# A change to a kernel

A Trainium2 kernel in Tile. Each change is traced through the code before it is run; then its result is given, and at the end why.

## The inputs

From the reference program:

~~~python
kernel_name = 'mk_hybrid_d1_jaxref_r8_484a71'
~~~

The reference program's inputs, by name, type and shape:

~~~text
L0_attn_a_x: float32 [4, 256, 512]
L0_attn_a_w_attn: float32 [1536, 512]
L0_attn_a_w_proj: float32 [512, 512]
L0_attn_a_adapter_wte: float32 [10, 512]
L0_attn_a_gating: float32 [1]
L0_attn_b_in_proj_w: float32 [18560, 512]
L0_attn_b_conv_w: float32 [10240, 1, 4]
L0_attn_b_conv_b: float32 [10240]
L0_attn_b_dt_bias: float32 [128]
L0_attn_b_A_log: float32 [128]
L0_attn_b_D: float32 [128]
L0_attn_b_norm_w: float32 [8192]
L0_attn_b_out_w: float32 [512, 8192]
L0_ffn_weight: float32 [512, 512]
L0_ffn_bias: float32 [512]
L0_ffn_centroids: float32 [64, 512]
L0_ffn_assignments: int32 [512]
~~~

## The kernel

This version passes the check below. Parts that the changes do not touch are left out, as marked.

~~~python
from contextlib import ExitStack
import numpy as np
import concourse.bass as bass
import concourse.tile as tile
from concourse import mybir
from concourse._compat import with_exitstack
F32 = mybir.dt.float32
F32R = mybir.dt.float32r
BF16 = mybir.dt.bfloat16
I32 = mybir.dt.int32
U32 = mybir.dt.uint32
AF = mybir.ActivationFunctionType
ALU = mybir.AluOpType
AX = mybir.AxisListType
PSUM = bass.MemoryType.PSUM
DRAM = bass.MemoryType.DRAM
P = 128
B, L, C = 4, 256, 512
NT = B * L
TT = NT // P
KC = C // P
NH, HD = 32, 16
NA = 10
# ... lines 24 to 27 left out
NCL = 64
FH = (NCL + C) // 2
# ... lines 30 to 69 left out
):
    nc = tc.nc
    load = nc.sync.dma_start
# ... lines 73 to 81 left out
    stat = ctx.enter_context(tc.tile_pool(name="stat", bufs=4))
    def split(hl, v, engine=nc.vector):
        nc.scalar.copy(hl[0], v)
        engine.tensor_tensor(hl[1], v, hl[0].bitcast(F32), ALU.subtract)
    def mm3(o, ls, rs, first=True, last=True):
        n = len(ls)
        for k in range(n):
            (lh, ll), (rh, rl) = ls[k], rs[k]
            nc.tensor.matmul(o, lh, rh, start=(first and k == 0), stop=False)
            nc.tensor.matmul(o, lh, rl, start=False, stop=False)
            nc.tensor.matmul(o, ll, rh, start=False, stop=(last and k == n - 1))
# ... lines 93 to 95 left out
    def primed(func):
        r = stat.tile([P, 6], F32, name="primed", tag="st")[:, 0:1]
        tc.keep_in_program_order(nc.scalar.activation(r, ones[:, 0:1], func))
    class Norm:
        def __init__(self, name):
            self.mv = keep.tile([P, TT, 2], F32, name=f"{name}mv")
            self.rstd = keep.tile([P, TT], F32, name=f"{name}rs")
        def stats(self, t, pin=lambda ins: ins):
            st = stat.tile([P, 6], F32, name="st", tag="st")
            pin(nc.vector.bn_stats(st, x[:, t, :]))
            pin(nc.vector.bn_aggr(self.mv[:, t, :], st))
        def root(self, a, b):
            r = self.rstd[:, a:b]
            ins = nc.scalar.activation(r, self.mv[:, a:b, 1], AF.Sqrt, bias=eps)
            nc.vector.reciprocal(r, r)
            return ins.ins
# ... lines 112 to 115 left out
        def scale_there(self, t, xn):
            nc.scalar.activation(
                xn, x[:, t, :], AF.Identity, bias=self.mv[:, t, 1:2], scale=self.rstd[:, t : t + 1]
            )
        def scale(self, t, xn):
            nc.vector.tensor_scalar(
                xn, x[:, t, :], self.mv[:, t, 0:1], self.rstd[:, t : t + 1],
                ALU.subtract, ALU.mult,
            )
        def turn(self, xn, tr, xs):
            for k in range(KC):
                nc.tensor.transpose(tr[:, k, :], xn[:, k * P : (k + 1) * P], ident)
            split(xs, tr)
        def turned(self, t, xn, tr, xs):
            self.scale(t, xn)
            self.turn(xn, tr, xs)
    class Feed:
        def __init__(self, name, w1, p2):
            self.norm = Norm(name)
            self.name, self.p2 = name, p2
            t = lambda n, s, d=F32: w1.tile(s, d, name=f"{name}{n}")
            self.bias = t("b", [P, C])
            load(self.bias, ffb.to_broadcast([P, C]))
            idx = t("i", [NCL, 1])
            load(idx, cst[:NCL, COLS["idx"][0] : COLS["idx"][1]])
            asg_i = t("a", [NCL, C], I32)
            load(asg_i, asg.to_broadcast([NCL, C]))
# ... lines 143 to 155 stand in the diff
            for j, o in enumerate(halves):
                mm3(o, [[v[:, k, :] for v in xs] for k in range(KC)],
                    [[v[:, k, j, :] for v in self.w] for k in range(KC)])
            small = lambda n, w: p2.tile([P, w], F32, name=f"{self.name}{n}", tag=f"f{n}")
            nm = small("nm", 1)
            nc.vector.tensor_reduce(nm, pa[:, :NCL], AX.X, ALU.max, negate=True)
            nc.vector.tensor_scalar(nm, nm, 10.0, None, ALU.mult)
            e, se = small("e", NCL), small("se", 1)
            nc.scalar.activation(e, pa[:, :NCL], AF.Exp, bias=nm, scale=10.0, accum_out=se)
            nc.vector.reciprocal(se, se)
            hit, sel = small("hit", NCL), small("sel", 1)
            nc.vector.tensor_scalar(hit, e, se, 0.01, ALU.mult, ALU.is_gt)
            nc.vector.tensor_reduce(sel, hit, AX.X, ALU.max)
            nc.vector.tensor_tensor(self.hits, self.hits, hit, ALU.max)
            new = self.new[:, t, :]
            m = FH - NCL
            nc.vector.tensor_tensor(new[:, :m], pa[:, NCL:], self.bias[:, :m], ALU.add)
            nc.vector.tensor_tensor(new[:, m:], pb, self.bias[:, m:], ALU.add)
            nc.vector.scalar_tensor_tensor(new, new, sel, x[:, t, :], ALU.mult, ALU.add)
        def select(self, cnt, rows):
            nc.tensor.matmul(cnt, self.hits, ones, start=True, stop=True)
            csel = self.p2.tile([NCL, P], BF16, name=f"{self.name}c", tag="fc")
# ... lines 178 to 182 left out
    def attention(later):
        with ExitStack() as es:
# ... lines 185 to 187 left out
            p1 = pool("a1", 1)
            p2 = pool("a2", 2)
            p3 = pool("a3", 3)
            ps = pool("a_m", 3, space=PSUM)
            ps_s = pool("a_s", 4, space=PSUM)
            ps_y = pool("a_y", 1, space=PSUM)
            acon = w1.tile([P, NCOL_ATTN - NCOL_KEEP], F32, name="acon")
            col = lambda name: acon[:, COLS[name][0] - NCOL_KEEP : COLS[name][1] - NCOL_KEEP]
            rot = col("rot").rearrange("p (c f s d) -> p c f s d", c=2, f=2, s=2)
            identb = w1.tile([P, P], BF16, name="identb")
            negb = w1.tile([P, P], BF16, name="negb")
# ... lines 199 to 207 stand in the diff
            def normed(norm, t):
                xn = p1.tile([P, C], F32, name="axn", tag="axn")
                tr = ps.tile([P, KC, P], F32, name="tr", tag="m")
                xs = [p2.tile([P, KC, P], F32R, name=f"axs{j}", tag=f"axs{j}") for j in range(2)]
                norm.turned(t, xn, tr, xs)
                return xs
            def projected(xs, w, where):
                pq = where[0].tile([P, C], F32, name="pq", tag=where[1])
                mm3(pq, [[v[:, k, :] for v in xs] for k in range(KC)],
                    [[v[:, k, :] for v in w] for k in range(KC)])
                return pq
            def rotated(pq, c, f, name):
# ... lines 220 to 223 left out
                t1 = p2.tile([P, NH, HD], F32, name="t1", tag="t1")
                nc.vector.tensor_tensor(t1, pv, cos, ALU.mult)
                t2 = p1.tile([P, NH, HD], F32, name="t2", tag="t2")
# ... lines 227 to 229 left out
                r = p2.tile([P, NH, HD], F32, name=name, tag=name)
                nc.gpsimd.tensor_tensor(r, t1, t2, ALU.add)
                return r
            NS = 2
            stacks = [[w1.tile([P, 8, 4, HD], F32R, name=f"st{f}{i}") for i in range(NS)] for f in range(2)]
# ... lines 235 to 238 left out
            HI = (slice(0, 2), slice(0, 3, 2))
            LO = (2, 1)
            def stacked(src, f, n=P):
                st = stacks[f][turn_at[f] % NS]
                turn_at[f] += 1
                v = src.unsqueeze(2)
                nc.scalar.copy(st[:n, :, HI[f], :], v.to_broadcast([n, 8, 2, HD]))
                nc.gpsimd.tensor_tensor(
                    st[:n, :, LO[f], :], src, st[:n, :, 0, :].bitcast(F32), ALU.subtract
                )
                return st.rearrange("p h s d -> p (h s d)")
            wte_s = p1.tile([P, 2, C], F32, name="wte_s", tag="ya")
            wte_s = wte_s.rearrange("p c f -> p (c f)")[:, : KC * 80].rearrange("p (k a) -> p k a", k=KC)
            wt = [p1.tile([P, KC, 80], F32R, name=f"wt{j}") for j in range(2)]
            AW = 8 * NA
            akbd = w1.tile([P, 17 * AW], F32R, name="akbd")
            nc.gpsimd.memset(akbd.bitcast(F32), 0.0)
            def adapter_weights():
                pk = ps.tile([80, C], F32, name="pk", tag="m")
                mm3(pk, [[v[:, k, :] for v in wt] for k in range(KC)],
                    [[v[:, k, :] for v in wk_s] for k in range(KC)])
                ak = p2.tile([80, NH, HD], F32, name="ak", tag="t1")
# ... lines 261 to 266 left out
            def adapter_keys(ak):
                for q in range(4):
                    s = stacked(ak[:20, q * 8 : q * 8 + 8, :], 1, 20)
                    tr = ps.tile([P, 4, 2 * NA], F32, name="tra", tag="m")
                    for j in range(4):
                        nc.tensor.transpose(tr[:, j, :], s[:20, j * P : (j + 1) * P].bitcast(F32), ident[:20, :20])
                    o = akbd[:, 4 * q * AW : (4 * q + 5) * AW].rearrange("p (j w) -> p j w", j=4)
                    nc.scalar.copy(o[:, :, : 2 * NA], tr)
            avbd = w1.tile([80, 4, P], F32, name="avbd")
            def adapter_values():
                pv = ps.tile([80, C], F32, name="pv", tag="m")
                mm3(pv, [[v[:, k, :] for v in wt] for k in range(KC)],
                    [[v[:, k, :] for v in wv_s] for k in range(KC)])
                nc.vector.tensor_tensor(
                    avbd,
                    pv.rearrange("p (s c) -> p s c", s=4),
                    col("bdv")[:80].unsqueeze(1).to_broadcast([80, 4, P]),
                    ALU.mult,
                )
            vs = [w1.tile([P, 2, C + HD], F32, name=f"av{i}") for i in range(2)]
            for v in vs:
                nc.gpsimd.memset(v[:, :, C:], 0.0)
# ... lines 289 to 295 stand in the diff
                    qk[b, c, f] = rotated(projected(xs[c], w, where), c, f, f"r{f}{c}")
                yield "turn", r
                xs.append(normed(norm, 2 * b))
                yield "long", r + 1
                made(0, 0)
                yield "turn", r + 1
                xs.append(normed(norm, 2 * b + 1))
                yield "long", r + 2
                made(0, 1)
                yield "long", r + 3
# ... lines 306 to 311 stand in the diff
            def pieces(b, q, f):
                st = [stacked(qk[b, c, f][:, q * 8 : q * 8 + 8, :], f) for c in range(2)]
                yield
                o = p2.tile([P, 4, L], F32R, name=f"pc{f}", tag=f"pc{f}")
                for c in range(2):
                    tr = ps.tile([P, 4, P], F32R, name="trp", tag="m")
                    for j in range(4):
                        nc.tensor.transpose(tr[:, j, :], st[c][:, j * P : (j + 1) * P], con)
                    cs = slice(c * P, (c + 1) * P)
                    nc.scalar.copy(o[:, :, cs], tr) if f else nc.vector.tensor_copy(o[:, :, cs], tr)
                turned_.setdefault((b, q), []).append(o)
                yield
            def adapter_scores(b, q):
                pa = ps.tile([AW, L], F32, name="pa", tag="m")
                for j in range(4):
                    n = (4 * q + j) * AW
                    nc.tensor.matmul(
                        pa, akbd[:, n : n + AW], turned_[b, q][0][:, j, :], start=(j == 0), stop=(j == 3)
                    )
                sa = p2.tile([AW, 4, P], F32, name="sa", tag="paT").rearrange("p s i -> p (s i)")[:, :L]
                nc.scalar.copy(sa, pa)
                yield
                tr = ps.tile([P, 2, AW], F32, name="tra", tag="m")
                for c in range(2):
                    nc.tensor.transpose(tr[:, c, :], sa[:, c * P : (c + 1) * P], ident[:AW, :AW])
                nc.scalar.copy(
                    state[b]["as"][:, :, q * 8 : q * 8 + 8, :].rearrange("p c h a -> p c (h a)"), tr
                )
            state = {}
            def begin(b):
                state[b] = {
                    "as": p1.tile([P, 2, NH, NA], F32, name="as"),
                    "rs": p2.tile([P, 2, NH], F32, name="rs"),
                    "y": p1.tile([P, 2, C], F32, name="y"),
                    "ya": p1.tile([P, 2, C], F32, name="ya", tag="ya"),
                    "yT": [p1.tile([P, KC, L], F32R, name=f"yT{j}") for j in range(2)],
                }
            def scores(b, u):
                qT, kT = turned_[b, u // 2]
                rs = state[b]["rs"]
                es_ = [p2.tile([P, 4, (c + 1) * P], F32, name=f"e{c}", tag=f"e{c}") for c in range(2)]
                made = []
                for c in (1, 0):
                    n = (c + 1) * P
                    pair = [ps_s.tile([P, 2, n], F32, name="sc", tag="sc") for _ in range(2)]
                    for j in range(2):
                        blk = (u % 2) * 2 + j
                        for pr in range(2):
                            rows = slice(64 * pr, 64 * pr + 64)
                            nc.tensor.matmul(
                                pair[pr][:, j, :], qT[rows, blk, c * P : (c + 1) * P],
                                kT[rows, blk, :n], start=(j == 0), stop=False,
                            )
                    made += [(c, pr, sc) for pr, sc in enumerate(pair)]
                for c, pr, sc in made:
                    n = (c + 1) * P
                    nc.tensor.matmul(
                        sc[:, :, n - P :], identb, negb.unsqueeze(1).to_broadcast([P, 2, P]),
                        start=False, stop=True,
                    )
                    nm = p3.tile([P, 2], F32, name="nmx", tag="nmx", bufs=4)
                    nc.vector.tensor_reduce(nm, sc, AX.X, ALU.max, negate=True)
                    for j in range(2):
                        h = 4 * u + 2 * j + pr
                        nc.scalar.activation(
                            es_[c][:, 2 * j + pr, :], sc[:, j, :], AF.Exp,
                            bias=nm[:, j : j + 1], accum_out=rs[:, c, h : h + 1],
                        )
                return es_
            def turn(es_):
                e0, e1 = (
                    p2.tile([P, 4, (2 - c) * P], F32, name=f"eT{c}", tag=f"eT{c}") for c in range(2)
                )
                for src, k, dst in (
                    (es_[0], 0, e0[:, :, :P]), (es_[1], 0, e0[:, :, P:]), (es_[1], 1, e1)
                ):
                    pt = ps.tile([P, 4, P], F32, name="ptr", tag="m")
                    for j in range(4):
                        nc.tensor.transpose(pt[:, j, :], src[:, j, k * P : (k + 1) * P], ident)
                    nc.scalar.copy(dst, pt) if k else nc.vector.tensor_copy(dst, pt)
                return e0, e1
            def weigh(b, u, eT):
                v = vs[b % 2]
                py = ps_y.tile([P, L], F32, name="py", tag="py")
                for j in range(4):
                    h = 4 * u + j
                    nc.tensor.matmul(
                        py[32 * j : 32 * j + 32, :], v[:, 0, h * HD : h * HD + 32], eT[0][:, j, :],
                        start=True, stop=False,
                    )
                for j in range(4):
                    h = 4 * u + j
                    nc.tensor.matmul(
                        py[32 * j : 32 * j + 32, P:], v[:, 1, h * HD : h * HD + 32], eT[1][:, j, :],
                        start=False, stop=True,
                    )
                ys = p2.tile([P, L], F32, name="ys")
                nc.scalar.copy(ys, py)
                return ys
            def gathered(b, u, ys):
                tr = ps.tile([P, 2, 4, 32], F32, name="try", tag="m")
                for c in range(2):
                    nc.tensor.transpose(
                        tr[:, c].rearrange("p h d -> p (h d)"), ys[:, c * P : (c + 1) * P], ident
                    )
                st = state[b]
                ry = p2.tile([P, 2, 4], F32, name="ry")
                nc.vector.reciprocal(ry, st["rs"][:, :, 4 * u : 4 * u + 4])
                nc.vector.tensor_tensor(
                    st["y"][:, :, 64 * u : 64 * u + 64].rearrange("p c (h d) -> p c h d", h=4),
                    tr[:, :, :, :HD], ry.unsqueeze(3).to_broadcast([P, 2, 4, HD]), ALU.mult,
                )
            def adapted(b):
                st = state[b]
                sc = st["as"].rearrange("p c h a -> p (c h) a")
                wide = lambda v: v.unsqueeze(2).to_broadcast([P, 2 * NH, NA])
                nm = p1.tile([P, 2 * NH], F32, name="anm")
                nc.vector.tensor_reduce(nm, sc, AX.X, ALU.max, negate=True)
                nc.gpsimd.tensor_tensor(sc, sc, wide(nm), ALU.add)
                nc.scalar.activation(sc, sc, AF.Exp, scale=float(4.0 / np.sqrt(np.float32(C))))
                sa = p1.tile([P, 2 * NH], F32, name="asum")
                nc.vector.tensor_reduce(sa, sc, AX.X, ALU.add)
                nc.vector.reciprocal(sa, sa)
                nc.vector.tensor_scalar(sa, sa, gate_s, None, ALU.mult)
                nc.gpsimd.tensor_tensor(sc, sc, wide(sa), ALU.mult)
                yield "turn", 8 * b + 8
                paTs = []
                for c in range(2):
                    pt = ps.tile([80, 4, P], F32, name="pt", tag="m")
                    for s in range(4):
                        h = c * NH + s * 8
                        nc.tensor.transpose(
                            pt[:, s, :], sc[:, h : h + 8, :].rearrange("p h a -> p (h a)"), ident
                        )
                    paTs.append(p2.tile([80, 4, P], F32, name="paT", tag="paT"))
                    nc.scalar.copy(paTs[c], pt)
                yield "values", 8 * b + 9
                for c in range(2):
                    pa = ps.tile([P, C], F32, name="pya", tag="m")
                    for s in range(4):
                        nc.tensor.matmul(
                            pa[:, s * P : (s + 1) * P], paTs[c][:, s, :], avbd[:, s, :],
                            start=True, stop=True,
                        )
                    nc.scalar.copy(st["ya"][:, c, :], pa)
            def closed(b, ks):
                st = state[b]
                for k in ks:
                    y = st["y"][:, :, k * P : (k + 1) * P]
                    nc.vector.tensor_tensor(y, y, st["ya"][:, :, k * P : (k + 1) * P], ALU.add)
                yield "turn", 0
                for k in ks:
                    y = st["y"][:, :, k * P : (k + 1) * P]
                    tr = ps.tile([P, L], F32, name="try2", tag="m")
# ... lines 466 to 507 stand in the diff
                yield "long", 0
                f.tile(t, xs, [ps.tile([P, FH], F32, name="pd", tag="m") for _ in range(2)])
            xv = x_in.rearrange("(t p) c -> p t c", p=P)
            load(x[:, 0, :], xv[:, 0, :])
            load(x[:, 1, :], xv[:, 1, :])
            cs = p2.tile([P, NH, HD], F32, name="cs", tag="t1").rearrange("p h d -> p (h d)")
            load(cs[:, :P], cst[:, :NCOL_KEEP])
            nc.vector.tensor_copy(con, cs[:, :P])
            warmed(ps.tile([P, C], F32, name="warm", tag="m"), [ones] * 10)
            wpool = inner.enter_context(tc.tile_pool(name="a_p", bufs=1))
            wq_s, wk_s, wv_s = (
                [wpool.tile([P, KC, C], F32R, name=f"{v}{j}") for j in range(2)] for v in ("wq", "wk", "wv")
            )
            for t in range(2):
                norm.stats(t)
            norm.root(0, 2)
            weights(wq_s, wq, "pc0", nc.vector)
            load(acon, cst[:, NCOL_KEEP:NCOL_ATTN])
            weights(wk_s, wk, "pc1", nc.vector)
            weights(wv_s, wv, "pc0", nc.gpsimd)
            load(x[:, 2:TT, :], xv[:, 2:TT, :])
            load(gate_s, gating.to_broadcast([P, 1]))
# ... lines 530 to 542 stand in the diff
                ak = adapter_weights()
                yield "turn", 0
                adapter_keys(ak)
                yield "long", 2
                asides.append(adapter_scores(0, 0))
                next(asides[-1])
# ... lines 549 to 557 stand in the diff
                    nexts.pop(j, None)
                else:
                    nexts[j] = v[0], v[1] if v[1] else i + 1
# ... lines 561 to 566 stand in the diff
                    pass
            part = pieces(0, 1, 0)
# ... lines 569 to 627 stand in the diff
            pool = lambda name, bufs, **kw: es.enter_context(tc.tile_pool(name=name, bufs=bufs, **kw))
            inside = lambda name, bufs, **kw: inner.enter_context(tc.tile_pool(name=name, bufs=bufs, **kw))
            freed = {"reuse_waits": "tile"}
            w0 = pool("m0", 1, **freed)
            nw_s = w0.tile([P, NB], F32, name="nw_s")
            rg_s = [w0.tile([P, TT], F32, name=f"rg{i}") for i in range(2)]
            nc.gpsimd.memset(w0.tile([P, 8], F32, name="fill0"), 0.0)
            po_ = pool("mo", 2, **freed)
            ps = pool("m_m", 2, space=PSUM, **freed)
            w1 = inside("m1", 1, **freed)
# ... lines 638 to 640 left out
            ps_p = es_p.enter_context(tc.tile_pool(name="m_p", bufs=2, space=PSUM, **freed))
            NW = win.shape[0]
            raws, pieces = {}, {}
            xs = [w1.tile([P, KC, NT], F32R, name=f"mx{i}") for i in range(2)]
            def fetch(i):
                if i < NW and i not in raws:
                    raws[i] = pw.tile([P, KC, P], F32, name="wr", tag="wr", bufs=3)
                    load(raws[i], win[i])
            def prepare(i):
                for n in range(i, i + 3):
                    fetch(n)
                if i < NW and i not in pieces:
                    pieces[i] = [pw.tile([P, KC, P], F32R, name=f"w{j}", tag=f"w{j}") for j in range(2)]
                    split(pieces[i], raws.pop(i), nc.gpsimd if i < 5 else nc.vector)
            def project(w, pp, cols):
                mm3(pp[:, cols], [[v[:, k, :] for v in w] for k in range(KC)],
                    [[v[:, k, cols] for v in xs] for k in range(KC)])
            wdt_s = pw.tile([P, KC, P], F32, name="wdt_s", tag="wr", bufs=3)
            load(wdt_s, wdt)
            wd = [pw.tile([P, KC, P], F32R, name=f"wd{i}", tag=f"w{i}") for i in range(2)]
            split(wd, wdt_s, nc.gpsimd)
            tri = w1.tile([P, 3 * P], F32, name="tri")
            load(tri, cst[:, COLS["tri"][0] : COLS["tri"][1]])
            dtb_s = w1.tile([P, 1], F32, name="dtb_s")
            load(dtb_s, dtb)
            a_s = w1.tile([P, 1], F32, name="a_s")
            load(a_s, alog)
# ... lines 668 to 672 left out
            load(cw_s, cw)
            cb_s = w1.tile([P, NB + 2 * G], F32, name="cb_s")
            load(cb_s, cb)
            load(nw_s, nw)
            nc.gpsimd.memset(w1.tile([P, 32], F32, name="fill1"), 0.0)
            dh = w1.tile([P, NB], F32, name="dh")
            load(dh, dskip)
            mnorm = Norm("m")
            feed.select(
                ps.tile([NCL, P], F32, name="cnt", tag="m"),
                ps_y.tile([P, B * L], F32, name="msk", tag="pyy")[:, :C],
            )
            first = [ps_p.tile([P, NT], F32, name="pp", tag="pp") for _ in range(2)]
            xns = {}
            def normalised(p):
# ... lines 688 to 690 left out
                if p < B:
                    for t in (2 * p, 2 * p + 1):
                        tr = ps.tile([P, KC, P], F32, name="tr", tag="m")
# ... lines 694 to 725 left out
            p2 = inside("m2", 2, **freed)
# ... lines 727 to 758 left out
            for half in range(2):
# ... lines 760 to 768 left out
                tr = ps.tile([P, 4, P], F32, name="trd", tag="m")
# ... lines 770 to 777 left out
                tr = ps.tile([P, 2, P], F32, name="trs", tag="m")
# ... lines 779 to 781 left out
                tr = ps.tile([P, 4, P], F32, name="trd", tag="m")
# ... lines 783 to 801 left out
            def scores(bt, ct):
                gm = p2.tile([P, B, 3, P], F32, name="gm", tag="gm")
                for b in range(B):
                    pg = ps.tile([P, 3, P], F32, name="pg", tag="m")
                    k0, k1 = bt[:, b * L : b * L + P], bt[:, b * L + P : (b + 1) * L]
                    q1 = ct[:, b * L + P : (b + 1) * L]
                    nc.tensor.matmul(
                        pg[:, 0:2, :].rearrange("p s i -> p (s i)"), k0, ct[:, b * L : (b + 1) * L],
                        start=True, stop=True,
                    )
                    nc.tensor.matmul(pg[:, 2, :], k1, q1, start=True, stop=True)
                    nc.vector.tensor_tensor(gm[:, b], pg, tri.rearrange("p (s i) -> p s i", s=3), ALU.mult)
                return gm
# ... lines 815 to 838 left out
            def turned(n, x2):
                xd = p2.tile([P, TT, P], F32, name="xd", tag="xd", bufs=1)
                for half in range(2):
                    yield xd
                    hs = slice(half * 4, half * 4 + 4)
                    tr = ps.tile([P, 4, P], F32, name="trx", tag="m")
# ... lines 845 to 895 left out
            def root(sq):
                pq = ps.tile([P, TT], F32, name="pqs", tag="m")
                for t in range(TT):
                    nc.tensor.matmul(
                        pq[:, t : t + 1], sq[:, t * P : (t + 1) * P], ones[:, 0:1], start=True, stop=True
                    )
                rg = rg_s.pop(0)
                rg_s.append(rg)
                nc.scalar.activation(rg, pq, AF.Sqrt, bias=eps, scale=1.0 / (GB * P))
                nc.vector.reciprocal(rg, rg)
                return rg
# ... lines 907 to 916 left out
            def partial(po, g, hl, half):
                ks = range(half * 4, half * 4 + 4)
# ... lines 919 to 953 left out
            for i in range(NB + 1):
# ... lines 955 to 963 left out
                if i < NB:
                    pp = projected("g", i)
                    gt = p2.tile([P, NT], F32, name="gt", tag="gt", bufs=1)
                    nc.scalar.activation(gt, pp, AF.Silu)
                    em = []
                    for h in (2 * i, 2 * i + 1):
                        with tc.issue_after(silus[2]) if i == 0 else ExitStack():
                            em.append(differences(h, rr.pop(h)))
                        if h + 2 < H:
                            rr[h + 2] = rows(h + 2)
                if gi == 0 and i >= GB:
                    todo = [(g - 1, t) for t in range(TT)]
                if gi == 1 and i >= GB:
                    rgs[g - 1] = root(sqs.pop(g - 1))
                if i < NB:
                    turning = turned(i, x2)
                    xd = next(turning)
                    next(turning)
                for _ in range(PER.get(gi, 0)):
                    if recalled:
                        q, t, hl = recalled.pop(0)
                        po = ps.tile([P, C], F32, name="pog", tag="m")
                        for half in range(2):
                            partial(po, q, hl[half], half)
                        scaled(q, t, po)
                if i < NB:
                    for _ in turning:
                        pass
                    if gi == 6 and g + 1 < G:
                        bt = conv(projected("b", g + 1), NB + g + 1, "gb", 3)
                    if gi == 7 and g + 1 < G:
                        ct = conv(projected("c", g + 1), NB + G + g + 1, "gb", 3)
                        gms[g + 1] = scores(bt, ct)
# ... lines 997 to 999 left out
                for _ in range(PER.get(gi + 1, 0) if i < NB else 0):
                    if todo:
                        q, t = todo.pop(0)
                        recalled.append((q, t, [recall(q, t, half) for half in range(2)]))
                if gi >= 6 and g < G:
                    ks = {6: (0, 1, 2, 3), 7: (4, 5, 6, 7)}[gi]
                    wos.setdefault(g, []).extend(out_weights(g, k) for k in ks)
            es_p.close()
            ps_o = pool("m_o", 4, space=PSUM, **freed)
            pos = {}
            def begun(t):
                pos[t] = ps_o.tile([P, C], F32, name="pog", tag="po")
                partial(pos[t], G - 1, recall(G - 1, t, 0), 0)
            for t in range(4):
                begun(t)
            rgs[G - 1] = root(sqs.pop(G - 1))
            es_y.close()
            inner.close()
# ... lines 1018 to 1023 stand in the diff
                where = (ps_o, "po") if t == TT - 1 else (ps_d, "pd")
                feed.tile(
                    t, turned_.pop(t), [where[0].tile([P, FH], F32, name="pd", tag=where[1]) for _ in range(2)]
                )
            for t in range(TT):
                po = pos.pop(t)
                partial(po, G - 1, recall(G - 1, t, 1), 1)
                scaled(G - 1, t, po)
                if t + 4 < TT:
                    begun(t + 4)
                feed.norm.stats(t)
                rooted = feed.norm.root(t, t + 1)
                with tc.issue_after(rooted) if t == TT - 1 else ExitStack():
                    for n in range(*{TT - 2: (0, 0), TT - 1: (t - 2, t)}.get(t, (max(0, t - 1), t))):
                        fed(n)
                xn = f2.tile([P, C], F32, name="gxn", tag="gxn")
                tr = ps.tile([P, KC, P], F32, name="tr", tag="m")
                turned_[t] = [f2.tile([P, KC, P], F32R, name=f"gxs{j}", tag=f"gxs{j}", bufs=3) for j in range(2)]
                feed.norm.turned(t, xn, tr, turned_[t])
            primed(AF.Exp)
            fed(TT - 1)
            feed.select(ps.tile([NCL, P], F32, name="cnt", tag="m"), ps.tile([P, C], F32, name="msk", tag="m"))
            for t in range(TT):
                feed.take(t)
                load(ov[:, t, :], x[:, t, :])
    later = ExitStack()
    mixer(attention(later), later)
def arrange(inputs):
    f = {k[3:]: np.asarray(v) for k, v in inputs.items()}
# ... lines 1053 to 1058 left out
    for n in range(NB):
        order += [NB + n, n]
        g, gi = divmod(n, GB)
        if g + 1 < G and gi == 6:
            order.append(2 * NB + g + 1)
        if g + 1 < G and gi == 7:
            order.append(2 * NB + G + g + 1)
    blocks = wi[: (2 * NB + 2 * G) * P].reshape(-1, P, KC, P)[order]
# ... lines 1067 to 1069 left out
    a = {
# ... lines 1071 to 1076 left out
        "wproj": turned(f["attn_a_w_proj"]),
# ... lines 1078 to 1092 left out
def kernel(**inputs):
# ... lines 1094 to 1097 left out
    for name, a in arrange(inputs).items():
        arrays[f"in_{name}_dram"] = a
        args.append(
            nc.dram_tensor(
# ... lines 1102 to 1104 left out
    args.append(nc.dram_tensor("out_0_dram", (NT, C), F32, kind="ExternalOutput").ap())
# ... lines 1106 to 1109 left out
~~~

## The check

Each version is built for the chip and then run in the instruction-level simulator with its race detector on. The run must end, and the outputs must be finite and agree with the reference within bounds. A version can fail by a data race, a semaphore race, a deadlock, NaN or inf, wrong values, a read of memory that it has not written, or a refusal by the build. The simulator fills memory that was never written with NaN and refuses most reads of bytes that still belong to an earlier tile. Tile gives a tile its slot at its first write; tiles of one tag take their slots in the order in which the code first writes them, while other ready work may be reordered; a deadlock over slots is found when the kernel is built.

## Change 1, to the kernel above

~~~diff
--- before.py
+++ after.py
@@ -143,13 +143,13 @@
             self.onehot = t("o", [NCL, C], BF16)
             nc.vector.tensor_scalar(self.onehot, asg_i, idx, None, ALU.is_equal)
             self.w = [t(f"w{j}", [P, KC, 2, FH], F32R) for j in range(2)]
-            for k in range(KC):
-                r = p2.tile([P, 2, FH], F32, name=f"{name}r", tag="fr")
-                load(r, ffw[:, k])
-                split([v[:, k] for v in self.w], r)
             self.new = t("x", [P, TT, C])
             self.hits = t("h", [P, NCL])
             nc.gpsimd.memset(self.hits, 0.0)
+        def weights(self, k, engine=nc.vector):
+            r = self.p2.tile([P, 2, FH], F32, name=f"{self.name}r", tag="fr")
+            load(r, ffw[:, k])
+            split([v[:, k] for v in self.w], r, engine)
         def tile(self, t, xs, halves):
             p2 = self.p2
             pa, pb = halves
@@ -199,9 +199,9 @@
             gate_s = w1.tile([P, 1], F32, name="gate_s")
             wp_s = [w1.tile([P, KC, C], F32R, name=f"wp{j}") for j in range(2)]
             norm = Norm("a")
-            def weights(w, src, tag, engine):
+            def weights(w, src, tag, engine, pool=p2):
                 for k in range(0, KC, 2):
-                    r = p2.tile([P, 2, C], F32, name="ar", tag=tag)
+                    r = pool.tile([P, 2, C], F32, name="ar", tag=tag)
                     load(r, src[:, k : k + 2, :])
                     for j in range(2):
                         split([v[:, k + j, :] for v in w], r[:, j, :], engine)
@@ -289,7 +289,7 @@
             qk, turned_ = {}, {}
             def prepared(b):
                 where = (ps, "m") if b else (ps_s, "sc")
-                r = 8 * (b - 1)
+                r = 8 * (b - 1) if b else -3
                 xs = []
                 def made(c, f):
                     w = wk_s if f else wq_s
@@ -306,6 +306,7 @@
                 made(1, 0)
                 yield "long", r + 4
                 made(1, 1)
+                where = (ps, "m")
                 for c in range(2):
                     yield "long", r + 5 + c
                     nc.scalar.copy(vs[b % 2][:, c, :C], projected(xs[c], wv_s, where))
@@ -466,42 +467,27 @@
                     for c in range(2):
                         nc.tensor.transpose(tr[:, c * P : (c + 1) * P], y[:, c, :], ident)
                     split([v[:, k, :] for v in st["yT"]], tr)
-                if 3 not in ks:
+                if 3 not in ks or b == B - 1:
                     return
-                st = state.pop(b)
-                pos = []
                 for c in range(2):
-                    if c == 0 or b < B - 1:
-                        yield "long", 8 * b + {B - 1: 0, B - 2: 12}.get(b, 14) + c
-                    pos.append(ps.tile([P, C], F32, name="po", tag="m"))
-                    cs = slice(c * P, (c + 1) * P)
-                    mm3(pos[c], [[v[:, k, cs] for v in st["yT"]] for k in range(KC)],
-                        [[v[:, k, :] for v in wp_s] for k in range(KC)])
-                    if b < B - 1:
-                        finished(b, c, pos[c])
-                if b < B - 1:
-                    return
-                for c, po in enumerate(pos):
-                    finished(b, c, po)
-                for t, xn in late.items():
-                    tr = ps.tile([P, KC, P], F32, name="tr", tag="m")
-                    xs = [p2.tile([P, KC, P], F32R, name=f"axs{j}", tag=f"axs{j}") for j in range(2)]
-                    feed.norm.turn(xn, tr, xs)
-                    late[t] = xs
+                    yield "long", 8 * b + (12 if b == B - 2 else 14) + c
+                    finished(b, c, projected_out(b, c))
+            def projected_out(b, c):
+                po = ps.tile([P, C], F32, name="po", tag="m")
+                cs = slice(c * P, (c + 1) * P)
+                mm3(po, [[v[:, k, cs] for v in state[b]["yT"]] for k in range(KC)],
+                    [[v[:, k, :] for v in wp_s] for k in range(KC)])
+                return po
             def finished(b, c, po):
                 t = 2 * b + c
                 ins = nc.vector.tensor_tensor(x[:, t, :], x[:, t, :], po, ALU.add)
                 if t == TT - 1:
                     tc.keep_in_program_order(ins)
-                if feed is None:
+                if b < B - 2:
                     return
                 feed.norm.stats(t)
-                feed.norm.root(t, t + 1)
-                if b < B - 1:
-                    slow.append(fed(feed, t))
-                else:
-                    late[t] = p2.tile([P, C], F32, name="axn", tag="t1")
-                    feed.norm.scale(t, late[t])
+                if b == B - 1 or c == 1:
+                    feed.norm.root(t if b == B - 1 else t - 1, t + 1)
             def fed(f, t):
                 yield "turn", 0
                 xs = normed(f.norm, t)
@@ -530,13 +516,6 @@
             load(wte_s, wte)
             nc.gpsimd.tensor_copy(identb, ident)
             nc.gpsimd.tensor_copy(negb, col("neg"))
-            for _ in prepared(0):
-                pass
-            for t in range(2, TT):
-                norm.stats(t)
-            norm.root(2, TT)
-            weights(wp_s, wproj, "pc1", nc.gpsimd)
-            jobs, slow = [], []
             def adapter():
                 split(wt, wte_s)
                 yield "long", 0
@@ -549,9 +528,9 @@
                 adapter_values()
             n = B * 8
             es_, eTs, yss = {}, {}, {}
-            feed, late = None, {}
+            feed = None
             asides, nexts = [], {}
-            FEEDS = (25, 26, 27, 29, 31, 32)
+            FEEDS = {28: 0, 29: 1, 31: 2}
             def moved(j, i):
                 v = next(j, None)
                 if v is None:
@@ -561,6 +540,14 @@
             def step(stage, i):
                 for j in [j for j, (s, r) in nexts.items() if s == stage and r <= i]:
                     moved(j, i)
+            first = prepared(0)
+            moved(first, -9)
+            while nexts[first][1] < 2:
+                moved(first, -9)
+            nexts[first] = "long", 0
+            for t in range(2, TT):
+                norm.stats(t)
+            norm.root(2, TT)
             begin(0)
             for f in range(2):
                 for _ in pieces(0, 0, f):
@@ -569,59 +556,94 @@
             next(part)
             moved(adapter(), -1)
             with tc.manual_schedule(engines={nc.tensor.engine}):
-                for i in range(n + 6):
+                for i in range(n):
                     b, u = divmod(i, 8)
-                    if i < n:
-                        if u == 0:
-                            if i:
-                                begin(b)
-                            if b + 1 < B:
-                                moved(prepared(b + 1), i)
-                        es_[i] = scores(b, u)
-                    if i == n - 8:
+                    if u == 0:
+                        if i:
+                            begin(b)
+                        if b + 1 < B:
+                            moved(prepared(b + 1), i)
+                    es_[i] = scores(b, u)
+                    if i in FEEDS:
+                        moved(fed(feed, FEEDS[i]), i - 1)
+                    if i == 3:
+                        weights(wp_s, wproj, "ya", nc.gpsimd, p1)
+                    if u % 2 == 0 and i > 0:
+                        asides.append(adapter_scores(b, u // 2))
+                        next(asides[-1])
+                    step("long", i)
+                    if part:
+                        next(part)
+                    part = None
+                    step("values", i)
+                    if 2 <= i:
+                        yss[i - 2] = weigh(*divmod(i - 2, 8), eTs.pop(i - 2))
+                    if 1 <= i:
+                        eTs[i - 1] = turn(es_.pop(i - 1))
+                    if 3 <= i:
+                        gathered(*divmod(i - 3, 8), yss.pop(i - 3))
+                    while asides:
+                        next(asides.pop(0), 0)
+                    step("turn", i)
+                    if u == 7:
+                        moved(adapted(b), i)
+                    if 3 <= i:
+                        if (i - 3) % 8 == 6:
+                            moved(closed((i - 3) // 8, (0, 1, 2)), i)
+                        if (i - 3) % 8 == 7:
+                            moved(closed((i - 3) // 8, (3,)), i)
+                    b, u = divmod(i + 3, 8)
+                    if b < B:
+                        part = pieces(b, u // 2, (i + 1) % 2)
+                        next(part)
+                    if i == 23:
                         inner.close()
                         feed = Feed("f", *(
                             later.enter_context(
                                 tc.tile_pool(name=f"f{v}", bufs=v, side="right", reuse_waits="tile")
                             ) for v in (1, 2)
                         ))
-                        for t in range(4):
-                            feed.norm.stats(t)
+                    if i in range(23, 27):
+                        feed.weights(i - 23, nc.gpsimd)
+                        feed.norm.stats(i - 23)
+                    if i == 26:
                         feed.norm.root(0, 4)
-                        slow += [fed(feed, t) for t in range(4)]
-                    if i in FEEDS:
-                        moved(slow.pop(0), i - 1)
-                    step("long", i)
-                    if part:
-                        next(part)
-                    part = None
-                    if i < n and u % 2 == 0 and i > 0:
-                        asides.append(adapter_scores(b, u // 2))
-                        next(asides[-1])
-                    step("values", i)
-                    if 2 <= i <= n + 1:
-                        yss[i - 2] = weigh(*divmod(i - 2, 8), eTs.pop(i - 2))
-                    if 1 <= i <= n:
-                        eTs[i - 1] = turn(es_.pop(i - 1))
-                    if 3 <= i < n + 3:
-                        gathered(*divmod(i - 3, 8), yss.pop(i - 3))
-                    while asides:
-                        next(asides.pop(0), 0)
-                    step("turn", i)
-                    if i < n and u == 7:
-                        moved(adapted(b), i)
-                    if 3 <= i < n + 3:
-                        if (i - 3) % 8 == 6:
-                            moved(closed((i - 3) // 8, (0, 1, 2)), i)
-                        if (i - 3) % 8 == 7:
-                            moved(closed((i - 3) // 8, (3,)), i)
-                    b, u = divmod(i + 3, 8)
-                    if b < B and i < n:
-                        part = pieces(b, u // 2, (i + 1) % 2)
-                        next(part)
-                assert not nexts and not slow
-            for t, xs in late.items():
-                feed.tile(t, xs, [ps_s.tile([P, FH], F32, name="pd", tag="sc") for _ in range(2)])
+                b = B - 1
+                step("long", n)
+                yss[n - 2] = weigh(b, 6, eTs.pop(n - 2))
+                eTs[n - 1] = turn(es_.pop(n - 1))
+                gathered(b, 5, yss.pop(n - 3))
+                step("turn", n)
+                moved(fed(feed, 3), n - 1)
+                step("turn", n)
+                step("long", n + 1)
+                step("values", n + 1)
+                yss[n - 1] = weigh(b, 7, eTs.pop(n - 1))
+                gathered(b, 6, yss.pop(n - 2))
+                moved(closed(b, (0, 1, 2)), n)
+                moved(fed(feed, 4), n)
+                step("turn", n + 1)
+                gathered(b, 7, yss.pop(n - 1))
+                moved(closed(b, (3,)), n)
+                step("long", n + 2)
+                moved(fed(feed, 5), n)
+                step("turn", n + 2)
+                pos = [projected_out(b, c) for c in range(2)]
+                late = {}
+                for c, po in enumerate(pos):
+                    t = 2 * b + c
+                    finished(b, c, po)
+                    late[t] = p2.tile([P, C], F32, name="axn", tag="t1")
+                    feed.norm.scale(t, late[t])
+                step("long", n + 3)
+                for t, xn in late.items():
+                    tr = ps.tile([P, KC, P], F32, name="tr", tag="m")
+                    xs = [p2.tile([P, KC, P], F32R, name=f"axs{j}", tag=f"axs{j}") for j in range(2)]
+                    feed.norm.turn(xn, tr, xs)
+                    late[t] = xs
+                for t, xs in late.items():
+                    feed.tile(t, xs, [ps_s.tile([P, FH], F32, name="pd", tag="sc") for _ in range(2)])
+                assert not nexts, nexts
             return feed
     def mixer(feed, later):
         with ExitStack() as es, ExitStack() as inner:
@@ -1018,6 +1040,8 @@
             ps_d = pool("f_d", 2, space=PSUM, side="right", **freed)
             f1, f2 = pool("f1", 1, **freed), pool("f2", 2, **freed)
             feed = Feed("g", f1, f2)
+            for k in range(KC):
+                feed.weights(k)
             ov = out.rearrange("(t p) c -> p t c", p=P)
             turned_ = {}
             def fed(t):
~~~

### Trace

1. The diff in order.
 - `Feed.__init__` loses its weight loop. `Feed.weights(k, engine)` loads `ffw[:, k]` into tag `fr` of `self.p2` and splits it.
 - Attention `weights` gains `pool=p2`.
 - `prepared(b)`: `r` is -3 for b=0 (was -8), and `where` becomes `(ps, "m")` before the value projections.
 - `closed` ends early for b=3. `projected_out` is new. `finished` returns for b < 2 and roots tiles 4 and 5 together.
 - The full run of `prepared(0)` and the early `wp_s` load go. `FEEDS` becomes a dict.
 - `prepared(0)` is advanced by `moved`, then parked in `nexts` as `"long", 0`.
 - The loop covers i=0..31. `wp_s` loads at i=3 through `p1` tag `ya`. Feed is built at i=23, its weights come at 23..26, and a hand-written tail follows.
 - The mixer adds `feed.weights(k)` for k=0..3.

2. Do the new Feed weights have legal operands and the right order? `v[:, k]` of `[P, KC, 2, FH]` is `[P, 2, FH]`, the shape of `r`. The GpSimd subtract has only SBUF operands, so the rule that GpSimd cannot reach PSUM is kept. The loop writes k=0..3 at i=23..26. `fed(feed, 0)` starts at i=28 with stage turn 28, then long 29, where `feed.tile` first reads `self.w`. In the mixer, all four calls stand directly after the constructor and before any `fed`. Writers precede readers in both places.

3. Does closing `inner` at i=23 free `wq_s`, `wk_s` or `wv_s` too early? `prepared(3)` starts at i=16 with r=16. Its yields are turn 16, long 17, turn 17, long 18, 19, 20, 21, 22. The last value projection runs at i=22, before `inner.close()` at the end of trip 23.

4. Does the `ya` tag with one slot order correctly? First writes come as `wte_s` (before the loop), two `ar` tiles at i=3, then `state[0]["ya"]` in `adapted(0)` at stage values 9. `wte_s` is read by `split(wt, wte_s)` in `moved(adapter(), -1)`. `begin(0)` only names its tile; no slot is taken before the first write. Each `ar` tile is `[P, 2, C]`, the size of the tag. `wp_s` is first read at long 14 by `projected_out(0, 0)`, so its writes at i=3 come first.

5. Are feed statistics taken on finished x? `closed(1, (3,))` is started at i=18, turns at 19, then runs long 22 and 23, finishing tiles 2 and 3. `feed.norm.stats(0..3)` follow at the ends of trips 23..26, and `root(0, 4)` at 26. For b=2 the long stages are 28 and 29: stats(4), stats(5), `root(4, 6)`. `fed(feed, 4)` and `fed(feed, 5)` come in the tail. These are ordered by the code.

6. `prepared(0)` by hand, with r=-3. Its yields are: turn -3, long -2, turn -2, long -1, long 0, long 1, then `yield "long", r + 5 + c`, which gives 2 for c=0 and 3 for c=1. `moved` stores `v[1] if v[1] else i + 1`, so the 0 becomes -9+1 = -8. The `while nexts[first][1] < 2` loop sees -3, -2, -2, -1, -8, 1, 2 and stops at 2. At that point `made(1, 1)` and the change of `where` have run, and the generator is suspended before the c=0 value copy. No value projection has been done.

7. What follows `nexts[first] = "long", 0`? At i=0, `step("long", 0)` resumes the generator. It writes `vs[0][:, 0, :C]` and reaches the yield for c=1. `moved` then overwrites the entry with `("long", 3)`, because 3 is nonzero. At i=1, 3 <= 1 is false. At i=2, 3 <= 2 is false. `vs[0][:, 1, :C]` is therefore written only at i=3.

8. Who reads `vs[0][:, 1]` first? At i=2, `if 2 <= i` runs `weigh(*divmod(0, 8), eTs.pop(0))`, that is b=0, u=0. `eTs[0]` exists from i=1. Its second loop multiplies `v[:, 1, h * HD : h * HD + 32]` by `eT[1][:, j, :]` for h=0..3, reading columns 0..79 of row 1.

9. Could another line have written those bytes? The only other writer of `vs` is `nc.gpsimd.memset(v[:, :, C:], 0.0)`, columns 512..527. `prepared(2)`, the next user of `vs[0]`, starts at i=8. The removed `for _ in prepared(0): pass` was what completed both chunks before the loop. Could the scheduler put the i=3 copy ahead of the i=2 matmul? The copy is traced after the read of the same bytes, which makes it a write-after-read, so it must wait for the matmul. The read meets unwritten memory on every schedule.

10. Is it harmless by masking? `vs` comes from `w1`, with no earlier tile printed on those bytes, so they hold the NaN fill. The product lands in `py[32 * j : 32 * j + 32, P:]`, `ys` carries it on, and `gathered` transposes it against `ident`. Nothing masks it. At i=3 `step("long", 3)` precedes `weigh(0, 1)`, so only head group u=0 of batch 0 is hit.

11. The tail. After i=31, fed(2) waits at long 32 and `adapted(3)` at turn 32. `eTs[30]` and `es_[31]` exist, and `yss` is popped at 29, 30 and 31. `closed(3, (0, 1, 2))` turns at 33 and `closed(3, (3,))` at turn 34, both before `projected_out(3, c)`. `state[3]` is no longer popped, so `yT` is found. fed(5) finishes at long 35, so `assert not nexts` holds. PSUM tag `m` carries two `po` tiles, which `finished` reads before the two `pd` tiles are needed.

12. Forecast. One fault was found, and it is certain on all schedules: `weigh(0, 0)` at i=2 reads `vs[0][:, 1, 0:80]` before its only writer at i=3. There is no missing wait, since Tile orders the later write behind the read, and no circular slot demand was seen. The first event should be the read of never-written SBUF; NaN in the output would be its consequence if the simulator let it through.

Verdict before the run: it reads memory that it has not written, or goes out of bounds (chance of passing: 4 in 100).

### Result

The version read memory that it had not written, or went out of bounds.

~~~text
RuntimeError: Attempt to read data for sbuf tensor av0_112 (id: 27) accessed memory that's uninitialized
~~~

## Trying a fix

Steps 7 and 8 of the trace found this fault. The message's `av0_112` is `vs[0]`, named `av0`: `weigh(0, 0)` at i=2 reads its row 1, which the entry `("long", 3)` fills only at i=3. A repair must bring that threshold to 2, with the first value projection still parked.

~~~diff
--- before.py
+++ after.py
@@ -290,5 +290,5 @@
             def prepared(b):
                 where = (ps, "m") if b else (ps_s, "sc")
-                r = 8 * (b - 1) if b else -3
+                r = 8 * (b - 1) if b else -4
                 xs = []
                 def made(c, f):
@@ -543,5 +543,5 @@
             first = prepared(0)
             moved(first, -9)
-            while nexts[first][1] < 2:
+            while nexts[first][1] < 1:
                 moved(first, -9)
             nexts[first] = "long", 0
~~~

With r=-4 the stored thresholds run -4, -3, -3, -2, -1, -8, 1, so the loop stops at the same yield as before. Row 0 is filled at i=0 and row 1 at i=2, where `step("long", 2)` precedes `weigh`. The old `axs` tile is then also read before `prepared(1)` writes its second pair at turn 2. No tile is added. The remaining risk is a second fault in the new tail or in space, hidden so far. Chance of passing: 87 in 100.

The patched version passed the check.

The pass bears out that row 1 was the unwritten part: row 0 is still filled at i=0, and only the row 1 write moves, from i=3 to i=2. The patch cures the fault; the patched version was not run on a chip. It gives up one trip of row 1's deferral. The threshold did not have to be exactly 2: a lower one also fills row 1 before `weigh(0, 0)`. In `moved`, `v[1] if v[1] else i + 1` still turns a computed 0 into a default, but that played no part in the fault: 0 and -8 both lie below the loop's bound, before and after the patch.

## Why change 1 failed

The deciding rule comes from the code: each value chunk must be written before its first `weigh`, at the latest by `step("long", i)` of the same trip, which stands above `weigh`. In the kernel before the change, `for _ in prepared(0): pass` protected these lines.

The result on a chip would be wrong as well (not run): the matmul would take leftover SBUF bytes, and the later copy does not repair `py`.

The trace in hindsight. The forecast was right, and for the right cause. Steps 6 to 8 decided it, and they hold. Recounted: columns 0..79 (48 + 32 = 80), the memset's 512..527, and the tail, where fed(5) goes from turn 33, resumed at 34, to long 35. Step 10 rested partly on left-out lines ("no earlier tile printed"), but the message says uninitialized, which settles that doubt. The patched version keeps the tail and the `ya` loads unchanged, so the orders closed in steps 4 and 11 stand under the check.

To carry over. When a fully drained generator is turned into staged work, list each yield's stage number, its override and its falsy default, and compare the trip of every write with the trip of its first reader.
